# A change to a kernel

A Trainium2 kernel in Tile for eight cores. Each change is traced through the code before it is run; then its result is given, and at the end why.

## The inputs

From the reference program:

~~~python
kernel_name = 'mk_adaln_d1_jaxref_r4_9c84b6'
~~~

The reference program's inputs, by name, type and shape, before any split over the cores:

~~~text
L0_attn_X: bfloat16 [4, 512, 512]
L0_attn_W_in: bfloat16 [1536, 512]
L0_attn_b_in: bfloat16 [1536]
L0_attn_W_out: bfloat16 [512, 512]
L0_attn_b_out: bfloat16 [512]
L0_ffn_gate_w: bfloat16 [64, 512]
L0_ffn_gu_w: bfloat16 [64, 256, 512]
L0_ffn_dp_w: bfloat16 [64, 512, 128]
L0_ffn_sh_gate_w: bfloat16 [128, 512]
L0_ffn_sh_up_w: bfloat16 [128, 512]
L0_ffn_sh_down_w: bfloat16 [512, 128]
L0_ffn_sh_gate1_w: bfloat16 [1, 512]
L0_c: bfloat16 [4, 512]
L0_wmod: bfloat16 [512, 3072]
~~~

## The kernel

This version passes the check below. Lines that stand in the diff are not repeated here, as marked.

~~~python
import numpy as np
import concourse.bass as bass
import concourse.tile as tile
from concourse import mybir
F32 = mybir.dt.float32
I32 = mybir.dt.int32
BF = mybir.dt.bfloat16
ACT = mybir.ActivationFunctionType
OP = mybir.AluOpType
ALL = [list(range(8))]
def input_shard_spec():
    return {
        "L0_attn_X": (("core_a", "core_b"), "hbm", None),
        "L0_c": (("core_a", "core_b"), None),
        "L0_ffn_gu_w": (("core_a", "core_b", "hbm"), None, None),
        "L0_ffn_dp_w": (("core_a", "core_b", "hbm"), None, None),
    }
def _tables():
# ... lines 19 to 25 stand in the diff
    return rope, sel
def kernel(tc: tile.TileContext, ins: dict, outs: list) -> None:
    nc = tc.nc
    from contextlib import ExitStack
    with ExitStack() as es, nc.allow_non_contiguous_dma(reason="small permuted loads"), nc.allow_low_precision(reason="bf16 compute"):
        cst = es.enter_context(tc.sbuf_pool(name="cst", bufs=1))
        wk = es.enter_context(tc.sbuf_pool(name="wk", bufs=2))
        psp = es.enter_context(tc.psum_pool(name="ps", bufs=4))
        def ps(name, dt=F32):
            return psp.tile([128, 1024 if dt == F32 else 2048], dt, name=name, tag="ps")
        pid = nc.partition_id()
# ... lines 37 to 92 stand in the diff
        onec = cst.tile([128, 1], BF, name="onec")
        nc.gpsimd.memset(onec[:], 1.0)
        iota = cst.tile([128, 32], BF, name="iota")
        nc.gpsimd.iota(iota[:], pattern=[[1, 32]], base=1, channel_multiplier=0, allow_small_or_imprecise_dtypes=True)
        ones = cst.tile([1, 128], BF, name="ones")
# ... lines 98 to 130 stand in the diff
                nc.scalar.copy(out[:], p)
                return out
            if mode == "plus1":
                nc.vector.tensor_scalar(out[:], p, 1.0, None, op0=OP.add)
                return out
            sg = wk.tile([128, 512], F32, name="sgn", tag="w2k")
            nc.vector.tensor_scalar(sg[:], p, 0.0, 0.5, op0=OP.is_ge, op1=OP.subtract)
            nc.vector.scalar_tensor_tensor(out[:], p, 4.0, sg[:], op0=OP.mult, op1=OP.mult)
            nc.vector.scalar_tensor_tensor(out[:], out[:], 0.5, sg[:], op0=OP.max, op1=OP.mult)
            return out
        def layernorm(src):
            st = wk.tile([128, 6], F32, name="st")
            nc.vector.bn_stats(st[:], src)
            mv = wk.tile([128, 2], F32, name="mv")
            nc.vector.bn_aggr(mv[:], st[:])
            ve = wk.tile([128, 1], F32, name="ve")
            nc.vector.tensor_scalar(ve[:], mv[:, 1:2], 1e-5, None, op0=OP.add)
            rs = wk.tile([128, 1], F32, name="rs")
            nc.gpsimd.tensor_tensor(rs[:], ve[:], mhalf[:, 0:1], op=OP.pow)
            return mv, rs
        def transposes(blocks, dst, eng):
            p = ps("tp", BF)
            for i, b in enumerate(blocks):
                nc.tensor.transpose(p[:, i * 128 : i * 128 + b.shape[0]], b, ident[: b.shape[0], : b.shape[0]])
            n = len(blocks) * 128
            if eng is nc.scalar:
# ... lines 157 to 167 stand in the diff
                for t in range(2):
                    nc.tensor.transpose(p[:, ch * 256 + t * 128 : ch * 256 + t * 128 + 128], z[:, t, ch * 128 : (ch + 1) * 128], ident[:])
            for ch in range(4):
                if ch % 2:
                    nc.scalar.activation(dst[:, ch, :], p[:, ch * 256 : ch * 256 + 256], ACT.Identity, bias=modc[:, sh_j, ch : ch + 1], scale=modc[:, sc_j, ch : ch + 1])
                else:
# ... lines 174 to 188 stand in the diff
                nc.tensor.matmul(p, hT[:, ch, t * 128 : (t + 1) * 128], winT[:, m, ch, :], start=(ch == 0), stop=False)
            nc.tensor.matmul(p, ones[:], b_in[:, m * 512 : (m + 1) * 512], start=False, stop=True)
# ... lines 191 to 202 stand in the diff
            pv = proj(2, t)
            ss = wk.tile([128, 1], F32, name="ss")
            junk = wk.tile([128, 512], BF, name="junk")
            nc.scalar.activation(junk[:], pk, ACT.Square, accum_out=ss[:])
            nc.vector.tensor_scalar(ss[:], ss[:], 1e-24, None, op0=OP.max)
            rin = wk.tile([128, 1], BF, name="rin")
            nc.gpsimd.tensor_tensor(rin[:], ss[:], mhalf[:, 0:1], op=OP.pow)
            kr = wk.tile([128, 512], BF, name="kr")
            rope_apply(pk, t, kr)
            kv = wk.tile([128, 512], BF, name="kv", tag="kv")
            nc.vector.tensor_tensor(kv[:], pv, kr[:], op=OP.mult)
            nc.tensor.matmul(pa[0:1, 0:512], rin[:], kv[:], start=(t == 0), stop=(t == 1))
        a_mine = cst.tile([1, 512], F32, name="a_mine")
        nc.vector.tensor_copy(a_mine[:], pa[0:1, 0:512])
        a_all = cst.tile([8, 512], F32, name="a_all")
        with tc.collective(replica_groups=ALL, shared_outs=[a_all[:]], sems=1) as cc:
            (s0,) = cc.sems
            inc = cc.remote_dma_broadcast_einops(a_all[:], a_mine[:], remote_sem=s0, repeat="R p f -> S (R p) f")
            cc.wait_inc(s0, inc, acquire=[a_all[:]])
        pq = ps("pq", BF)
        for t in range(2):
            p = proj(0, t)
            qr = wk.tile([128, 512], BF, name="qr", tag="kv")
            rope_apply(p, t, qr)
            for ch in range(4):
                nc.tensor.transpose(pq[:, ch * 256 + t * 128 : ch * 256 + t * 128 + 128], qr[:, ch * 128 : (ch + 1) * 128], ident[:])
        woutT = cst.tile([128, 4, 512], BF, name="woutT", tag="V0")
        def wout_cols(b, ch):
# ... lines 231 to 242 stand in the diff
        acol = cst.tile([128, 4], F32, name="acol")
        nc.vector.tensor_copy(acol[:], pac[:, 0:4])
        qaT = cst.tile([128, 4, 256], BF, name="qaT")
        for ch in range(4):
            if ch % 2:
                nc.scalar.activation(qaT[:, ch, :], pq[:, ch * 256 : ch * 256 + 256], ACT.Identity, scale=acol[:, ch : ch + 1])
            else:
                nc.vector.tensor_scalar(qaT[:, ch, :], pq[:, ch * 256 : ch * 256 + 256], acol[:, ch : ch + 1], None, op0=OP.mult)
        x2 = cst.tile([128, 2, 512], F32, name="x2")
        h2 = cst.tile([128, 2, 512], BF, name="h2", tag="z1")
# ... lines 253 to 269 stand in the diff
            for t in range(2):
                nc.tensor.transpose(pz[:, ch * 256 + t * 128 : ch * 256 + t * 128 + 128], h2[:, t, ch * 128 : (ch + 1) * 128], ident[:])
        nc.vector.tensor_copy(h2T[:, 0:2, :], pz[:, 0:512].rearrange("p (c f) -> p c f", c=2))
        nc.scalar.copy(h2T[:, 2:4, :], pz[:, 512:1024].rearrange("p (c f) -> p c f", c=2))
        h2all = cst.tile([128, 8, 2, 512], BF, name="h2all", tag="T5")
        with tc.collective(replica_groups=ALL, shared_outs=[h2all[:]], sems=1) as cc:
# ... lines 276 to 310 stand in the diff
        with tc.collective(replica_groups=ALL, shared_outs=[pwR[:]], sems=1) as cc:
            (s0,) = cc.sems
            inc = cc.remote_dma_broadcast_einops(pwR[:], pwS[:], remote_sem=s0, rearrange="R (S q) f -> S q R f")
            cc.wait_inc(s0, inc, acquire=[pwR[:]])
        shT = cst.tile([128, 2, 4, 128], BF, name="shT")
        transposes([shg[:, m, ch * 128 : (ch + 1) * 128] for m in range(2) for ch in range(4)], shT[:].rearrange("p m c f -> p (m c f)"), nc.vector)
        shdT = cst.tile([128, 512], BF, name="shdT")
        transposes([shd[:, b, :] for b in range(4)], shdT[:], nc.scalar)
        pgg = ps("shps")
        for m in range(2):
            for ch in range(4):
                nc.tensor.matmul(pgg[:, m * 256 : m * 256 + 256], shT[:, m, ch, :], h2T[:, ch, :], start=(ch == 0), stop=(ch == 3))
        sact = wk.tile([128, 256], BF, name="sact", tag="rt1")
        nc.scalar.activation(sact[:], pgg[:, 0:256], ACT.Silu)
        sint = wk.tile([128, 256], BF, name="sint", tag="rt2")
        nc.vector.tensor_tensor(sint[:], pgg[:, 256:512], sact[:], op=OP.mult)
        nc.vector.tensor_scalar(shgate[:], shgate[:], 1.0, 0.5, op0=OP.add, op1=OP.mult)
        shout = cst.tile([128, 2, 512], F32, name="shout")
        for t in range(2):
# ... lines 330 to 343 stand in the diff
                o = (t * 8 + k) * 8
                nc.tensor.transpose(pd[:, o : o + 8], pwR[:].rearrange("e r (q b) -> e (r q) b", b=16)[:, :, t * 8 + k], ident[0:8, 0:8])
        wv = cst.tile([128, 2, 8, 8], BF, name="wv")
        mask = cst.tile([128, 128], BF, name="mask")
        nc.vector.tensor_scalar(mask[:], pd[:, 0:128], 0.0, None, op0=OP.is_gt)
        nc.scalar.copy(wv[:].rearrange("p t k e -> p (t k e)"), pd[:, 0:128])
        prk = ps("prk")
        nc.tensor.matmul(prk[:, 0:128], tri[:], mask[:], start=True, stop=True)
        nc.tensor.matmul(prk[0:1, 512:640], onec[:], mask[:], start=True, stop=True)
        pos = cst.tile([128, 2, 8, 8], BF, name="pos")
        nc.vector.tensor_tensor(pos[:].rearrange("p t k e -> p (t k e)"), prk[:, 0:128], mask[:], op=OP.mult)
        cmax = cst.tile([1, 16], F32, name="cmax")
        nc.vector.tensor_reduce(cmax[:], prk[0:1, 512:640].rearrange("p (b e) -> p b e", e=8), axis=mybir.AxisListType.X, op=OP.max)
        tmax = cst.tile([1, 2], I32, name="tmax")
        nc.vector.tensor_reduce(tmax[:], cmax[:].rearrange("p (t k) -> p t k", t=2), axis=mybir.AxisListType.X, op=OP.max)
        P, Pw = {}, {}
        S4 = [128, 2, 8, 32]
        def onehot(t):
            P[t] = cst.tile([128, 8, 8, 32], BF, name=f"P{t}")
            Pw[t] = cst.tile([128, 8, 8, 32], BF, name=f"Pw{t}", tag=("V0", "Pw1")[t])
            for q in range(4):
# ... lines 365 to 370 stand in the diff
            ev[0] += 1
            if ev[0] % 2:
                nc.scalar.copy(dst, src)
            else:
                nc.vector.tensor_copy(dst, src)
        xg, it, y, PwT = {}, {}, {}, {}
        recv = cst.tile([128, 2, 8, 512], BF, name="recv")
        def gather(t):
            xf = cst.tile([128, 8192], BF, name=f"xg{t}", tag=("T4", "T2")[t])
            xg[t] = xf[:].rearrange("p (c r s) -> p c r s", c=4, r=8)
            for q in range(4):
                for c2 in range(2):
                    p = ps("pgx")
                    for c in range(2):
                        ch = 2 * c2 + c
                        for h in range(2):
                            r = 2 * q + h
                            nc.tensor.matmul(p[:, c * 512 + h * 256 : c * 512 + h * 256 + 256], h2all[:, r, t, ch * 128 : (ch + 1) * 128], P[t][:, r].rearrange("p e s -> p (e s)"), start=True, stop=True)
                    evac(xg[t][:, 2 * c2 : 2 * c2 + 2, 2 * q : 2 * q + 2, :].rearrange("p c r s -> p c (r s)"), p[:].rearrange("p (c f) -> p c f", c=2))
        def gateup(t):
            it[t] = cst.tile([128, 8, 8, 32], BF, name=f"it{t}", tag=f"U{t}")
            for e2 in range(4):
                p = ps("pgu")
                for m in range(2):
                    for eo in range(2):
                        e = 2 * e2 + eo
                        for ch in range(4):
                            nc.tensor.matmul(p[:, m * 512 + eo * 256 : m * 512 + eo * 256 + 256], guT[:, e, m, ch, :], xg[t][:, ch, :, e * 32 : (e + 1) * 32], start=(ch == 0), stop=(ch == 3))
                si = wk.tile([128, 512], BF, name="si", tag="junk")
                nc.scalar.activation(si[:], p[:, 0:512], ACT.Silu)
                nc.vector.tensor_tensor(it[t][:, 2 * e2 : 2 * e2 + 2].rearrange("p e r s -> p (e r s)"), p[:, 512:1024], si[:], op=OP.mult)
        def transP(t):
            if t == 0:
                PwT["all"] = cst.tile([128, 4096], BF, name="PwT", tag="U2")
            pt_f = PwT["all"][:, t * 2048 : (t + 1) * 2048]
            PwT[t] = pt_f.rearrange("p (r h k) -> p r h k", r=8, h=2)
            for q in range(2):
                p = ps("ppt", BF)
                for r in range(4):
                    for h in range(2):
                        o = (r * 2 + h) * 128
                        nc.tensor.transpose(p[:, o : o + 128], Pw[t][:, 4 * q + r, 4 * h : 4 * h + 4, :].rearrange("p e s -> p (e s)"), ident[:])
                evac(pt_f[:, q * 1024 : (q + 1) * 1024], p[:, 0:1024])
        def down(t):
            yf = cst.tile([128, 8192], BF, name=f"y{t}", tag=("T3", "T4")[t])
            y[t] = yf[:].rearrange("p (r h f) -> p r h f", r=8, h=2)
            for r in range(8):
                p = ps("pdn")
                for h in range(2):
                    for k in range(4):
                        e = 4 * h + k
                        nc.tensor.matmul(p[32 * k : 32 * k + 32, h * 512 : (h + 1) * 512], it[t][:, e, r, :], dpT[:, e, :], start=True, stop=True, tile_position=(0, 32 * k))
                evac(y[t][:, r].rearrange("p h f -> p (h f)"), p[:])
        def combine(t):
            for q in range(4):
                p = ps("pcb")
                for rr in range(2):
                    r = 2 * q + rr
                    for h in range(2):
                        nc.tensor.matmul(p[:, rr * 512 : (rr + 1) * 512], PwT[t][:, r, h, :], y[t][:, r, h, :], start=(h == 0), stop=(h == 1))
                evac(part_f[:, t * 4096 + q * 1024 : t * 4096 + (q + 1) * 1024], p[:])
        def overflow(t):
            PE, DVE = mybir.EngineType.PE, mybir.EngineType.DVE
            cnt = nc.values_load(tmax[0:1, t : t + 1], min_val=0, max_val=128, skip_runtime_bounds_check_because="a count of at most 128 tokens")
            with tc.If(cnt > 32):
                fl = cst.tile([1, 24], F32, name="fl")
                for w in range(3):
                    nc.vector.tensor_scalar(fl[:, 8 * w : 8 * w + 8], cmax[:, t * 8 : t * 8 + 8], 32.0 * (w + 1), None, op0=OP.is_gt)
                nn = cst.tile([1, 1], I32, name="nn")
                nc.vector.tensor_reduce(nn[:], fl[:], axis=mybir.AxisListType.X, op=OP.add)
                nc.vector.tensor_tensor(fl[:], fl[:], iota[0:1, 0:24], op=OP.mult)
                li = cst.tile([1, 24], F32, name="li")
                for w in range(3):
                    nc.vector.max(li[:, 8 * w : 8 * w + 8], fl[:])
                    nc.vector.match_replace(fl[:], li[:, 8 * w : 8 * w + 8], fl[:], -1.0)
                lii = cst.tile([1, 24], I32, name="lii")
                nc.vector.tensor_scalar(lii[:], li[:], -1.0, 0.0, op0=OP.add, op1=OP.max)
                posx = cst.tile([128, 24, 8], BF, name="posx", tag="b_in")
                wx = cst.tile([128, 24, 8], BF, name="wx", tag="b_in0")
                for w in range(3):
                    nc.vector.tensor_scalar(posx[:, 8 * w : 8 * w + 8, :], pos[:, t], -32.0 * (w + 1), None, op0=OP.add)
                    nc.vector.tensor_copy(wx[:, 8 * w : 8 * w + 8, :], wv[:, t])
                nreg = nc.values_load(nn[0:1, 0:1], min_val=0, max_val=24, skip_runtime_bounds_check_because="at most 24 windows")
                with tc.For_i(0, nreg) as i:
                    ix = nc.values_load(lii[0:1, bass.ds(i, 1)], engines=[PE, DVE], min_val=0, max_val=23, skip_runtime_bounds_check_because="a window index")
                    k = ix % 8
                    pxl = cst.tile([128, 8, 32], BF, name="pxl", tag="sbB")
                    shp = [128, 8, 32]
                    flat = lambda a: a.rearrange("p e s -> p (e s)")
                    nc.vector.tensor_tensor(pxl[:], posx[:, bass.ds(ix, 1), :].rearrange("p a e -> p (a e)").unsqueeze(2).to_broadcast(shp), iota[:].unsqueeze(1).to_broadcast(shp), op=OP.is_equal)
                    pwx = cst.tile([128, 8, 32], BF, name="pwx", tag="hT")
                    nc.vector.tensor_tensor(pwx[:], pxl[:], wx[:, bass.ds(ix, 1), :].rearrange("p a e -> p (a e)").unsqueeze(2).to_broadcast(shp), op=OP.mult)
                    p = ps("ogx")
                    for ch in range(4):
                        nc.tensor.matmul(p[:, ch * 256 : (ch + 1) * 256], h2all[:, bass.ds(k, 1), t, ch * 128 : (ch + 1) * 128].rearrange("p a f -> p (a f)"), flat(pxl[:]), start=True, stop=True)
                    xo = cst.tile([128, 4, 256], BF, name="xo", tag="gaB")
                    nc.scalar.copy(xo[:].rearrange("p c f -> p (c f)"), p[:])
                    p = ps("otp", BF)
                    for h in range(2):
                        nc.tensor.transpose(p[:, h * 128 : (h + 1) * 128], pwx[:, 4 * h : 4 * h + 4, :].rearrange("p e s -> p (e s)"), ident[:])
                    pto = cst.tile([128, 2, 128], BF, name="pto", tag="qaT")
                    nc.vector.tensor_copy(pto[:].rearrange("p h f -> p (h f)"), p[:, 0:256])
                    p = ps("ogu")
                    for e in range(8):
                        for m in range(2):
                            for ch in range(4):
                                nc.tensor.matmul(p[:, m * 512 + e * 32 : m * 512 + e * 32 + 32], guT[:, e, m, ch, :], xo[:, ch, e * 32 : (e + 1) * 32], start=(ch == 0), stop=(ch == 3))
                    so = cst.tile([128, 256], BF, name="so", tag="x_sb")
                    nc.scalar.activation(so[:], p[:, 0:256], ACT.Silu)
                    io = cst.tile([128, 8, 32], BF, name="io", tag="z1")
                    nc.vector.tensor_tensor(flat(io[:]), p[:, 512:768], so[:], op=OP.mult)
                    p = ps("odn")
                    for e in range(8):
                        q = 32 * (e % 4)
                        nc.tensor.matmul(p[q : q + 32, (e // 4) * 512 : (e // 4 + 1) * 512], io[:, e, :], dpT[:, e, :], start=True, stop=True, tile_position=(0, q))
                    yo = cst.tile([128, 2, 512], BF, name="yo", tag="cbB")
                    nc.scalar.copy(yo[:].rearrange("p h f -> p (h f)"), p[:])
                    p = ps("ocb")
                    for h in range(2):
                        nc.tensor.matmul(p[:, 0:512], pto[:, h, :], yo[:, h, :], start=(h == 0), stop=(h == 1))
                    dst = part_f[:, t * 4096 : (t + 1) * 4096].rearrange("p (k f) -> p k f", k=8)[:, bass.ds(k, 1), :].rearrange("p a f -> p (a f)")
                    nc.vector.tensor_tensor(dst, p[:, 0:512], dst, op=OP.add)
        def exchange(t):
            with tc.collective(replica_groups=ALL, shared_outs=[recv[:, t]], sems=1) as cc:
# ... lines 495 to 512 stand in the diff
        gateup(1)
        transP(1)
        part_f = cst.tile([128, 8192], BF, name="part", tag="T2")
        down(0)
        combine(0)
# ... lines 518 to 531 stand in the diff
~~~

## The check

Each version is built for the chip and then run in the instruction-level simulator with its race detector on. The run must end, and the outputs must be finite and agree with the reference within bounds. A version can fail by a data race, a semaphore race, a deadlock, NaN or inf, wrong values, a read of memory that it has not written, or a refusal by the build. The simulator fills memory that was never written with NaN and refuses most reads of bytes that still belong to an earlier tile. Tile gives a tile its slot at its first write; tiles of one tag take their slots in the order in which the code first writes them, while other ready work may be reordered; a deadlock over slots is found when the kernel is built. The race detector takes semaphore waits and drains, with what follows from them, as order. Queue order serves between TensorE's matmuls and transposes, except in the row-tile case below; on another engine it does not order a compute instruction's write after an earlier compute instruction's read, whatever the distance. It also counts as data races, when nothing orders them, two engines on one PSUM bank and 32-partition quadrant, reads included; two matmuls from different row tiles of one tiling mode into one bank and quadrant; and two Pool instructions in which different Q7 cores both read or both write the same 16 partitions, the cores being counted from each operand's start partition. A wait on an engine's compute instruction covers its earlier compute instructions. Most reads of SBUF or PSUM bytes last written under another tensor's name are refused, padding included.

## Change 1, to the kernel above

~~~diff
--- before.py
+++ after.py
@@ -19,7 +19,8 @@
     inv = 1.0 / 10000.0 ** (np.arange(0, 256, 2, dtype=np.float64) / 256)
     f = np.arange(512, dtype=np.float64)[:, None] * inv[None]
     c, s = np.cos(f), np.sin(f)
-    rope = np.concatenate([c, c, -s, s], 1).astype(np.float32)
+    import ml_dtypes
+    rope = np.concatenate([c, s], 1).astype(ml_dtypes.bfloat16)
     sel = np.zeros((8, 8, 1), np.float32)
     for r in range(8):
         sel[r, 2 * (r // 2) : 2 * (r // 2) + 2] = 1
@@ -37,56 +38,63 @@
         rope_np, sel_np = _tables()
         rope_d = nc.inline_tensor(rope_np, name="rope_t")
         sel_d = nc.inline_tensor(sel_np, name="sel_t")
-        id_d = nc.inline_tensor(np.eye(128, dtype=np.float32), name="id_t")
+        wz = cst.tile([128, 512], BF, name="wz")
+        nc.vector.memset(wz[:], 0.0)
+        ident = cst.tile([128, 128], BF, name="ident")
+        nc.gpsimd.memset(ident[:], 1.0)
+        nc.gpsimd.affine_select(ident[:], ident[:], pattern=[[1, 128]], compare_op=OP.is_equal, fill=0.0, base=0, channel_multiplier=-1)
+        warm = ps("warm")
+        def keep_warm(n):
+            for _ in range(n):
+                nc.tensor.matmul(warm[:, 0:512], wz[:, 0:128], wz[:], start=True, stop=True)
+        keep_warm(28)
         x_sb = cst.tile([128, 2, 512], BF, name="x_sb")
         nc.sync.dma_start(x_sb[:], ins["L0_attn_X"][0].rearrange("(t p) d -> p t d", p=128))
         cT = cst.tile([128, 4], BF, name="cT")
         nc.scalar.dma_start(cT[:], ins["L0_c"][0].rearrange("(k p) -> p k", p=128))
-        idf = cst.tile([128, 128], F32, name="idf")
-        nc.scalar.dma_start(idf[:], id_d[:])
-        ident = cst.tile([128, 128], BF, name="ident")
-        nc.vector.tensor_copy(ident[:], idf[:])
-        wmod = []
         wmt = [cst.tile([128, 8192], BF, name="wm03", tag="T0"), cst.tile([128, 4096], BF, name="wm45", tag="T1")]
+        wmod = [wmt[j // 4][:, (j % 4) * 2048 : (j % 4 + 1) * 2048].rearrange("p (k e) -> p k e", k=4) for j in range(6)]
         win_f = cst.tile([128, 8192], BF, name="win", tag="T2")
         win = win_f[:, 0:6144].rearrange("p (b d) -> p b d", d=512)
+        W_in = ins["L0_attn_W_in"]
         def load_mod(j):
-            w = wmt[j // 4][:, (j % 4) * 2048 : (j % 4 + 1) * 2048].rearrange("p (k e) -> p k e", k=4)
-            nc.sync.dma_start(w, ins["L0_wmod"][:, j * 512 : (j + 1) * 512].rearrange("(k p) e -> p k e", p=128))
-            return w
-        W_in = ins["L0_attn_W_in"]
-        wmod.append(load_mod(0))
-        wmod.append(load_mod(1))
-        for m in (1, 2, 0):
+            nc.sync.dma_start(wmod[j], ins["L0_wmod"][:, j * 512 : (j + 1) * 512].rearrange("(k p) e -> p k e", p=128))
+        def load_win(m):
             nc.sync.dma_start(win[:, 4 * m : 4 * m + 2, :], W_in[m * 512 : m * 512 + 256].rearrange("(p two) d -> p two d", two=2))
             nc.sync.dma_start(win[:, 4 * m + 2 : 4 * m + 4, :], W_in[m * 512 + 256 : m * 512 + 512].rearrange("(b p) d -> p b d", p=128))
-        rope = cst.tile([128, 2, 512], F32, name="rope", tag="U0")
+        load_win(1)
+        load_mod(1)
+        load_mod(0)
+        load_win(2)
+        b_in0 = cst.tile([1, 1536], BF, name="b_in0")
+        nc.scalar.dma_start(b_in0[:], ins["L0_attn_b_in"][:].unsqueeze(0))
+        rope = cst.tile([128, 2, 256], BF, name="rope")
         nc.scalar.dma_start(rope[:], rope_d[bass.ds((pid % 2) * 256, 256), :].rearrange("(t p) f -> p t f", p=128))
         selp = cst.tile([8, 1], F32, name="selp")
         nc.scalar.dma_start(selp[:], sel_d[bass.ds(pid, 1)].rearrange("a p o -> (a p) o"))
-        b_in0 = cst.tile([1, 1536], BF, name="b_in0")
-        nc.scalar.dma_start(b_in0[:], ins["L0_attn_b_in"][:].unsqueeze(0))
         b_out = cst.tile([1, 512], BF, name="b_out")
         nc.scalar.dma_start(b_out[:], ins["L0_attn_b_out"][:].unsqueeze(0))
-        wmod.append(load_mod(2))
+        load_win(0)
+        load_mod(2)
         wout = cst.tile([128, 4, 512], BF, name="wout", tag="U1")
         nc.sync.dma_start(wout[:], ins["L0_attn_W_out"].rearrange("(b p) d -> p b d", p=128))
-        for j in (3, 4, 5):
-            wmod.append(load_mod(j))
+        load_mod(4)
+        load_mod(3)
         gate = cst.tile([65, 512], BF, name="gate")
         nc.sync.dma_start(gate[0:64, :], ins["L0_ffn_gate_w"][:])
         nc.sync.dma_start(gate[64:65, :], ins["L0_ffn_sh_gate1_w"][:])
+        gu_f = cst.tile([128, 8192], BF, name="gu", tag="T3")
+        gu = gu_f[:].rearrange("p (b d) -> p b d", d=512)
+        dp = cst.tile([128, 32, 128], BF, name="dp", tag="U2")
+        for e in range(0, 8, 2):
+            nc.sync.dma_start(gu[:, 2 * e : 2 * e + 4, :], ins["L0_ffn_gu_w"][e : e + 2].rearrange("e (h p) d -> p (e h) d", p=128))
         shg = cst.tile([128, 2, 512], BF, name="shg")
         nc.sync.dma_start(shg[:, 0, :], ins["L0_ffn_sh_gate_w"][:])
         nc.sync.dma_start(shg[:, 1, :], ins["L0_ffn_sh_up_w"][:])
         shd = cst.tile([128, 4, 128], BF, name="shd")
         nc.sync.dma_start(shd[:], ins["L0_ffn_sh_down_w"].rearrange("(b p) i -> p b i", p=128))
-        gu_f = cst.tile([128, 8192], BF, name="gu", tag="T3")
-        gu = gu_f[:].rearrange("p (b d) -> p b d", d=512)
-        dp = cst.tile([128, 32, 128], BF, name="dp", tag="U2")
-        for e in range(0, 8, 2):
-            nc.sync.dma_start(gu[:, 2 * e : 2 * e + 4, :], ins["L0_ffn_gu_w"][e : e + 2].rearrange("e (h p) d -> p (e h) d", p=128))
         nc.sync.dma_start(dp[:], ins["L0_ffn_dp_w"].rearrange("e (b p) i -> p (e b) i", p=128))
+        load_mod(5)
         tri = cst.tile([128, 128], BF, name="tri")
         nc.gpsimd.memset(tri[:], 1.0)
         nc.gpsimd.affine_select(tri[:], tri[:], pattern=[[1, 128]], compare_op=OP.is_ge, fill=0.0, base=0, channel_multiplier=-1)
@@ -98,33 +106,28 @@
         nc.gpsimd.memset(ones[:], 1.0)
         mhalf = cst.tile([128, 2], F32, name="mhalf")
         nc.gpsimd.memset(mhalf[:], -0.5)
-        b_in = cst.tile([1, 1536], BF, name="b_in")
-        for m in (0, 1, 2):
-            nc.vector.tensor_copy(
-                b_in[:, m * 512 : m * 512 + 256].rearrange("p (two f) -> p two f", two=2),
-                b_in0[:, m * 512 : m * 512 + 256].rearrange("p (f two) -> p two f", two=2),
-            )
-            nc.vector.tensor_copy(b_in[:, m * 512 + 256 : m * 512 + 512], b_in0[:, m * 512 + 256 : m * 512 + 512])
         th = cst.tile([128, 4], F32, name="th")
         nc.scalar.activation(th[:], cT[:], ACT.Tanh, scale=0.5)
         nc.vector.scalar_tensor_tensor(th[:], th[:], 1.0, cT[:], op0=OP.add, op1=OP.mult)
-        sc = cst.tile([128, 4], BF, name="sc")
-        nc.vector.tensor_scalar(sc[:], th[:], 0.5, None, op0=OP.mult)
-        scb = cst.tile([128, 4, 128], BF, name="scb")
-        nc.vector.tensor_copy(scb[:], sc[:].unsqueeze(2).to_broadcast([128, 4, 128]))
+        nc.vector.tensor_scalar(th[:], th[:], 0.5, None, op0=OP.mult)
+        sc = cst.tile([128, 2, 4], BF, name="sc")
+        nc.vector.tensor_copy(sc[:, 0, :], th[:])
+        nc.vector.tensor_tensor(sc[:, 1, :], th[:], sc[:, 0, :], op=OP.subtract)
+        scb = cst.tile([128, 8, 128], BF, name="scb")
+        nc.gpsimd.tensor_copy(scb[:], sc[:].rearrange("p a k -> p (a k)").unsqueeze(2).to_broadcast([128, 8, 128]))
         modc = cst.tile([128, 6, 4], F32, name="modc")
         def mod_cols(js, plus1):
             p = ps("modps")
             for n, j in enumerate(js):
                 for ch in range(4):
                     for k in range(4):
-                        nc.tensor.matmul(p[:, n * 4 + ch : n * 4 + ch + 1], wmod[j][:, k, ch * 128 : (ch + 1) * 128], sc[:, k : k + 1], start=(k == 0), stop=(k == 3))
+                        nc.tensor.matmul(p[:, n * 4 + ch : n * 4 + ch + 1], wmod[j][:, k, ch * 128 : (ch + 1) * 128], sc[:, 0, k : k + 1], start=(k == 0), stop=(k == 3))
             for n, j in enumerate(js):
                 nc.vector.tensor_scalar(modc[:, j, :], p[:, n * 4 : n * 4 + 4], 1.0 if j in plus1 else 0.0, None, op0=OP.add)
         def mod_bcast(j, name, mode="clamp"):
             p = ps("modb")
-            for k in range(4):
-                nc.tensor.matmul(p[:, 0:512], scb[:, k, :], wmod[j][:, k, :], start=(k == 0), stop=(k == 3))
+            for k in range(8):
+                nc.tensor.matmul(p[:, 0:512], scb[:, k, :], wmod[j][:, k % 4, :], start=(k == 0), stop=(k == 7))
             p = p[:, 0:512]
             out = cst.tile([128, 512], F32, name=name)
             if mode == "raw":
@@ -157,11 +160,28 @@
                 nc.scalar.copy(dst, p[:, :n])
             else:
                 eng.tensor_copy(dst, p[:, :n])
+        winT_f = cst.tile([128, 8192], BF, name="winT", tag="T4")
+        winT = winT_f[:, 0:6144].rearrange("p (m c e) -> p m c e", m=3, c=4)
+        def win_T(m):
+            for c2 in range(2):
+                transposes(
+                    [win[:, 4 * m + b, ch * 128 : (ch + 1) * 128] for ch in (2 * c2, 2 * c2 + 1) for b in range(4)],
+                    winT[:, m, 2 * c2 : 2 * c2 + 2, :],
+                    nc.vector if c2 else nc.scalar,
+                )
+        win_T(1)
         z1 = cst.tile([128, 2, 512], BF, name="z1", tag="z1")
         for t in range(2):
             mv, rs = layernorm(x_sb[:, t, :])
             nc.vector.tensor_scalar(z1[:, t, :], x_sb[:, t, :], mv[:, 0:1], rs[:], op0=OP.subtract, op1=OP.mult)
         mod_cols([0, 1], [1])
+        b_in = cst.tile([1, 1536], BF, name="b_in")
+        for m in (1, 2, 0):
+            nc.gpsimd.tensor_copy(
+                b_in[:, m * 512 : m * 512 + 256].rearrange("p (two f) -> p two f", two=2),
+                b_in0[:, m * 512 : m * 512 + 256].rearrange("p (f two) -> p two f", two=2),
+            )
+            nc.gpsimd.tensor_copy(b_in[:, m * 512 + 256 : m * 512 + 512], b_in0[:, m * 512 + 256 : m * 512 + 512])
         def norm_T(z, sc_j, sh_j, dst):
             p = ps("zT", BF)
             for ch in range(4):
@@ -174,15 +194,8 @@
                     nc.vector.tensor_scalar(dst[:, ch, :], p[:, ch * 256 : ch * 256 + 256], modc[:, sc_j, ch : ch + 1], modc[:, sh_j, ch : ch + 1], op0=OP.mult, op1=OP.add)
         hT = cst.tile([128, 4, 256], BF, name="hT")
         norm_T(z1, 1, 0, hT)
-        winT_f = cst.tile([128, 8192], BF, name="winT", tag="T4")
-        winT = winT_f[:, 0:6144].rearrange("p (m c e) -> p m c e", m=3, c=4)
-        for m in (1, 2, 0):
-            for c2 in range(2):
-                transposes(
-                    [win[:, 4 * m + b, ch * 128 : (ch + 1) * 128] for ch in (2 * c2, 2 * c2 + 1) for b in range(4)],
-                    winT[:, m, 2 * c2 : 2 * c2 + 2, :],
-                    nc.vector if c2 else nc.scalar,
-                )
+        win_T(2)
+        win_T(0)
         def proj(m, t):
             p = ps("qkv")[:, 0:512]
             for ch in range(4):
@@ -191,12 +204,13 @@
             return p
         def rope_apply(p, t, dst):
             t1 = wk.tile([128, 256], BF, name="rt1")
-            nc.vector.tensor_tensor(t1[:], p[:, 0:256], rope[:, t, 0:256], op=OP.mult)
+            cc_, ss_ = rope[:, t, 0:128], rope[:, t, 128:256]
+            nc.vector.tensor_tensor(t1[:].rearrange("p (two f) -> p two f", two=2), p[:, 0:256].rearrange("p (two f) -> p two f", two=2), cc_.unsqueeze(1).to_broadcast([128, 2, 128]), op=OP.mult)
             t2 = wk.tile([128, 256], BF, name="rt2")
-            nc.vector.tensor_tensor(t2[:, 0:128], p[:, 128:256], rope[:, t, 256:384], op=OP.mult)
-            nc.vector.tensor_tensor(t2[:, 128:256], p[:, 0:128], rope[:, t, 384:512], op=OP.mult)
+            nc.vector.tensor_tensor(t2[:].rearrange("p (two f) -> p two f", two=2), p[:, 0:256].rearrange("p (two f) -> p two f", two=2), ss_.unsqueeze(1).to_broadcast([128, 2, 128]), op=OP.mult)
+            nc.vector.tensor_tensor(dst[:, 0:128], t1[:, 0:128], t2[:, 128:256], op=OP.subtract)
             nc.scalar.copy(dst[:, 256:512], p[:, 256:512])
-            nc.vector.tensor_tensor(dst[:, 0:256], t1[:], t2[:], op=OP.add)
+            nc.vector.tensor_tensor(dst[:, 128:256], t1[:, 128:256], t2[:, 0:128], op=OP.add)
         pa = ps("pa")
         for t in range(2):
             pk = proj(1, t)
@@ -231,12 +245,27 @@
             if ch < 2:
                 return wout[:, b, 0:256].rearrange("p (f two) -> p f two", two=2)[:, :, ch]
             return wout[:, b, ch * 128 : (ch + 1) * 128]
+        gaB = mod_bcast(2, "gaB")
         for c2 in range(2):
-            transposes([wout_cols(b, ch) for ch in (2 * c2, 2 * c2 + 1) for b in range(4)], woutT[:, 2 * c2 : 2 * c2 + 2, :], nc.vector if c2 else nc.scalar)
-        gaB = mod_bcast(2, "gaB")
+            p = ps("wtp", BF)
+            for n in range(8):
+                nc.tensor.transpose(p[:, n * 128 : (n + 1) * 128], wout_cols(n % 4, 2 * c2 + n // 4), ident[:])
+            nc.vector.tensor_tensor(woutT[:, 2 * c2 : 2 * c2 + 2, :], p[:, 0:1024].rearrange("p (c f) -> p c f", c=2), gaB[:].unsqueeze(1).to_broadcast([128, 2, 512]), op=OP.mult)
+        xg = cst.tile([128, 2, 512], F32, name="xg")
+        for t in range(2):
+            p = ps("pxg")[:, 0:512]
+            nc.tensor.matmul(p, ones[:], b_out[:], start=True, stop=False)
+            for ch in range(4):
+                nc.tensor.matmul(p[:, ch * 128 : (ch + 1) * 128], hT[:, ch, t * 128 : (t + 1) * 128], ident[:], start=False, stop=(ch == 3))
+            nc.vector.tensor_tensor(xg[:, t, :], p, gaB[:], op=OP.mult)
+            nc.gpsimd.tensor_tensor(xg[:, t, :], xg[:, t, :], x_sb[:, t, :], op=OP.add)
         cbB = mod_bcast(4, "cbB", "plus1")
         sbB = mod_bcast(3, "sbB", "raw")
-        gbB = mod_bcast(5, "gbB")
+        gateT = cst.tile([128, 4, 65], BF, name="gateT")
+        pg = ps("pg", BF)
+        for ch in range(4):
+            nc.tensor.transpose(pg[:, ch * 66 : ch * 66 + 65], gate[:, ch * 128 : (ch + 1) * 128], ident[0:65, 0:65])
+        nc.scalar.copy(gateT[:], pg[:, 0:264].rearrange("p (c f) -> p c f", c=4)[:, :, 0:65])
         pac = ps("pac")
         for ch in range(4):
             nc.tensor.matmul(pac[:, ch : ch + 1], a_all[0:8, ch * 128 : (ch + 1) * 128], selp[:], start=True, stop=True)
@@ -253,17 +282,21 @@
         for t in range(2):
             p = ps("py")[:, 0:512]
             for ch in range(4):
-                nc.tensor.matmul(p, qaT[:, ch, t * 128 : (t + 1) * 128], woutT[:, ch, :], start=(ch == 0), stop=False)
-            nc.tensor.matmul(p, ones[:], b_out[:], start=False, stop=False)
-            for ch in range(4):
-                nc.tensor.matmul(p[:, ch * 128 : (ch + 1) * 128], hT[:, ch, t * 128 : (t + 1) * 128], ident[:], start=False, stop=(ch == 3))
-            tmp = wk.tile([128, 512], F32, name="ytmp", tag="w2k")
-            nc.vector.tensor_tensor(tmp[:], p, gaB[:], op=OP.mult)
-            nc.vector.tensor_tensor(x2[:, t, :], tmp[:], x_sb[:, t, :], op=OP.add)
+                nc.tensor.matmul(p, qaT[:, ch, t * 128 : (t + 1) * 128], woutT[:, ch, :], start=(ch == 0), stop=(ch == 3))
+            nc.vector.tensor_tensor(x2[:, t, :], p, xg[:, t, :], op=OP.add)
             mv, rs = layernorm(x2[:, t, :])
             zt = wk.tile([128, 512], F32, name="zt", tag="w2k")
             nc.vector.scalar_tensor_tensor(zt[:], x2[:, t, :], mv[:, 0:1], cbB[:], op0=OP.subtract, op1=OP.mult)
             nc.vector.scalar_tensor_tensor(h2[:, t, :], zt[:], rs[:], sbB[:], op0=OP.mult, op1=OP.add)
+        gbB = mod_bcast(5, "gbB")
+        guT_f = cst.tile([128, 8192], BF, name="guT", tag="T0")
+        guT = guT_f[:].rearrange("p (e m c f) -> p e m c f", e=8, m=2, c=4)
+        dpT_f = cst.tile([128, 4096], BF, name="dpT", tag="T1")
+        dpT = dpT_f[:].rearrange("p (e f) -> p e f", e=8)
+        for e in range(8):
+            transposes([gu[:, 2 * e + m, ch * 128 : (ch + 1) * 128] for m in range(2) for ch in range(4)], guT[:, e].rearrange("p m c f -> p (m c f)"), nc.scalar)
+        for e in range(0, 8, 2):
+            transposes([dp[:, 4 * e + b, :] for b in range(8)], dpT[:, e : e + 2, :].rearrange("p e f -> p (e f)"), nc.scalar)
         h2T = cst.tile([128, 4, 256], BF, name="h2T")
         pz = ps("h2Tp", BF)
         for ch in range(4):
@@ -276,35 +309,37 @@
             (s0,) = cc.sems
             inc = cc.remote_dma_broadcast_einops(h2all[:].rearrange("p k t f -> p k (t f)"), h2[:].rearrange("p t f -> p (t f)"), remote_sem=s0, repeat="R (k q) f -> S (R q) k f", sizes={"q": 16})
             cc.wait_inc(s0, inc, acquire=[h2all[:]])
-        gateT = cst.tile([128, 4, 65], BF, name="gateT")
-        pg = ps("pg", BF)
-        for ch in range(4):
-            nc.tensor.transpose(pg[:, ch * 66 : ch * 66 + 65], gate[:, ch * 128 : (ch + 1) * 128], ident[0:65, 0:65])
-        nc.vector.tensor_copy(gateT[:], pg[:, 0:264].rearrange("p (c f) -> p c f", c=4)[:, :, 0:65])
         shgate = cst.tile([128, 2], F32, name="shgate")
+        pl = ps("pl")
+        for t in range(2):
+            for ch in range(4):
+                nc.tensor.matmul(pl[:, t * 512 : t * 512 + 65], h2T[:, ch, t * 128 : (t + 1) * 128], gateT[:, ch, :], start=(ch == 0), stop=(ch == 3))
+        pl2 = pl[:].rearrange("p (t f) -> p t f", t=2)
+        T2 = range(2)
+        lg = wk.tile([128, 2, 64], F32, name="lg")
+        nc.vector.tensor_copy(lg[:], pl2[:, :, 0:64])
+        m8 = wk.tile([128, 2, 8], F32, name="m8")
+        for t in T2:
+            nc.vector.max(m8[:, t], lg[:, t])
+        nm = wk.tile([128, 2], F32, name="nm")
+        nc.vector.tensor_scalar(nm[:], m8[:, :, 0], -1.0, None, op0=OP.mult)
+        ex = wk.tile([128, 2, 64], F32, name="ex")
+        for t in T2:
+            nc.scalar.activation(ex[:, t], lg[:, t], ACT.Exp, bias=nm[:, t : t + 1])
+        nc.scalar.activation(shgate[:], pl2[:, :, 64], ACT.Tanh, scale=0.5)
+        rep = wk.tile([128, 2, 64], F32, name="rep")
+        for t in T2:
+            nc.vector.match_replace(rep[:, t], m8[:, t], lg[:, t], -3.0e38)
+        num = wk.tile([128, 2, 64], F32, name="num")
+        den = wk.tile([128, 2], F32, name="den")
+        for t in T2:
+            nc.vector.scalar_tensor_tensor(num[:, t], rep[:, t], -2.9e38, ex[:, t], op0=OP.is_lt, op1=OP.mult, accum_out=den[:, t : t + 1])
+        nc.vector.reciprocal(den[:], den[:])
+        wt = wk.tile([128, 2, 64], BF, name="wt")
         pwT = ps("pwT", BF)
-        for t in range(2):
-            pl = ps("pl")
-            for ch in range(4):
-                nc.tensor.matmul(pl[:, 0:65], h2T[:, ch, t * 128 : (t + 1) * 128], gateT[:, ch, :], start=(ch == 0), stop=(ch == 3))
-            lg = wk.tile([128, 64], F32, name="lg")
-            nc.vector.tensor_copy(lg[:], pl[:, 0:64])
-            nc.scalar.activation(shgate[:, t : t + 1], pl[:, 64:65], ACT.Tanh, scale=0.5)
-            m8 = wk.tile([128, 8], F32, name="m8")
-            nc.vector.max(m8[:], lg[:])
-            nm = wk.tile([128, 1], F32, name="nm")
-            nc.vector.tensor_scalar(nm[:], m8[:, 0:1], -1.0, None, op0=OP.mult)
-            ex = wk.tile([128, 64], F32, name="ex")
-            nc.scalar.activation(ex[:], lg[:], ACT.Exp, bias=nm[:])
-            rep = wk.tile([128, 64], F32, name="rep")
-            nc.vector.match_replace(rep[:], m8[:], lg[:], -3.0e38)
-            num = wk.tile([128, 64], F32, name="num")
-            den = wk.tile([128, 1], F32, name="den")
-            nc.vector.scalar_tensor_tensor(num[:], rep[:], -2.9e38, ex[:], op0=OP.is_lt, op1=OP.mult, accum_out=den[:])
-            nc.vector.reciprocal(den[:], den[:])
-            wt = wk.tile([128, 64], BF, name="wt")
-            nc.vector.tensor_scalar(wt[:], num[:], den[:], None, op0=OP.mult)
-            nc.tensor.transpose(pwT[0:64, t * 128 : (t + 1) * 128], wt[:], ident[:])
+        for t in T2:
+            nc.vector.tensor_scalar(wt[:, t], num[:, t], den[:, t : t + 1], None, op0=OP.mult)
+            nc.tensor.transpose(pwT[0:64, t * 128 : (t + 1) * 128], wt[:, t], ident[:])
         pwS = cst.tile([64, 256], BF, name="pwS")
         nc.vector.tensor_copy(pwS[:].rearrange("p (q t k) -> p t k q", q=16, t=2), pwT[0:64, 0:256].rearrange("p (t k q) -> p t k q", t=2, q=16))
         pwR = cst.tile([8, 8, 256], BF, name="pwR")
@@ -330,14 +365,6 @@
             p = ps("psh")[:, 0:512]
             nc.tensor.matmul(p, sint[:, t * 128 : (t + 1) * 128], shdT[:], start=True, stop=True)
             nc.vector.tensor_scalar(shout[:, t, :], p, shgate[:, t : t + 1], None, op0=OP.mult)
-        guT_f = cst.tile([128, 8192], BF, name="guT", tag="T0")
-        guT = guT_f[:].rearrange("p (e m c f) -> p e m c f", e=8, m=2, c=4)
-        dpT_f = cst.tile([128, 4096], BF, name="dpT", tag="T1")
-        dpT = dpT_f[:].rearrange("p (e f) -> p e f", e=8)
-        for e in range(8):
-            transposes([gu[:, 2 * e + m, ch * 128 : (ch + 1) * 128] for m in range(2) for ch in range(4)], guT[:, e].rearrange("p m c f -> p (m c f)"), nc.vector if e % 2 else nc.scalar)
-        for e in range(0, 8, 2):
-            transposes([dp[:, 4 * e + b, :] for b in range(8)], dpT[:, e : e + 2, :].rearrange("p e f -> p (e f)"), nc.vector if e % 4 else nc.scalar)
         pd = ps("pd", BF)
         for t in range(2):
             for k in range(8):
@@ -365,6 +392,8 @@
                 nc.vector.tensor_tensor(
                     P[t][:, 2 * q : 2 * q + 2], pos[:, t, 2 * q : 2 * q + 2, :].unsqueeze(3).to_broadcast(S4), iota[:].unsqueeze(1).unsqueeze(1).to_broadcast(S4), op=OP.is_equal
                 )
+        def onehot_w(t):
+            for q in range(4):
                 nc.gpsimd.tensor_tensor(Pw[t][:, 2 * q : 2 * q + 2], P[t][:, 2 * q : 2 * q + 2], wv[:, t, 2 * q : 2 * q + 2, :].unsqueeze(3).to_broadcast(S4), op=OP.mult)
         ev = [0]
         def evac(dst, src):
@@ -495,18 +524,34 @@
                 (s0,) = cc.sems
                 inc = cc.remote_dma_broadcast_einops(recv[:, t], part_f[:, t * 4096 : (t + 1) * 4096].rearrange("p (k f) -> p k f", k=8), remote_sem=s0, rearrange="R (S q) k f -> S (k q) R f", sizes={"q": 16})
                 cc.wait_inc(s0, inc, acquire=[recv[:, t]])
-        fin = cst.tile([128, 1024], BF, name="fin")
+        fin = cst.tile([128, 2, 512], BF, name="fin")
+        every = [None, None]
         def final(t):
             p = ps("pc")[:, 0:512]
             for r in range(8):
                 nc.tensor.matmul(p, ident[:], recv[:, t, r, :], start=(r == 0), stop=(r == 7))
             acc = wk.tile([128, 512], F32, name="acc", tag="w2k")
-            nc.vector.tensor_tensor(acc[:], p, shout[:, t, :], op=OP.add)
-            nc.vector.tensor_tensor(acc[:], acc[:], gbB[:], op=OP.mult)
-            nc.vector.tensor_tensor(fin[:, t * 512 : (t + 1) * 512], acc[:], x2[:, t, :], op=OP.add)
+            nc.vector.tensor_tensor(acc[:], p, gbB[:], op=OP.mult)
+            nc.vector.tensor_tensor(fin[:, t, :], acc[:], shout[:, t, :], op=OP.add)
+        def spread(t):
+            if t == 0:
+                every[0] = cst.tile([128, 2, 8, 512], BF, name="every", tag="T3")
+            ev_ = every[0][:, t]
+            with tc.collective(replica_groups=ALL, shared_outs=[ev_], sems=1) as cc:
+                (s0,) = cc.sems
+                inc = cc.remote_dma_broadcast_einops(ev_, fin[:, t, :], remote_sem=s0, repeat="R p f -> S p R f")
+                cc.wait_inc(s0, inc, acquire=[ev_])
+            o = outs[0].rearrange("b (s t p) d -> t p (b s) d", s=2, t=2)[t]
+            nc.sync.dma_start(o[:, 0:4], ev_[:, 0:4])
+            nc.scalar.dma_start(o[:, 4:8], ev_[:, 4:8])
+        for t in range(2):
+            nc.gpsimd.tensor_tensor(shout[:, t, :], shout[:, t, :], gbB[:], op=OP.mult)
+            nc.gpsimd.tensor_tensor(shout[:, t, :], shout[:, t, :], x2[:, t, :], op=OP.add)
         onehot(0)
+        onehot_w(0)
         gather(0)
         onehot(1)
+        onehot_w(1)
         gather(1)
         gateup(0)
         transP(0)
@@ -518,14 +563,10 @@
         overflow(0)
         exchange(0)
         down(1)
+        final(0)
+        spread(0)
         combine(1)
         overflow(1)
         exchange(1)
-        final(0)
         final(1)
-        every = cst.tile([128, 8, 1024], BF, name="every", tag="T5")
-        with tc.collective(replica_groups=ALL, shared_outs=[every[:]], sems=1) as cc:
-            (s0,) = cc.sems
-            inc = cc.remote_dma_broadcast_einops(every[:], fin[:], remote_sem=s0, repeat="R p f -> S p R f")
-            cc.wait_inc(s0, inc, acquire=[every[:]])
-        nc.sync.dma_start(outs[0].rearrange("b (s t p) d -> p (b s t) d", s=2, t=2), every[:].rearrange("p r (t d) -> p (r t) d", t=2))
+        spread(1)
~~~

### Trace

1. Hunks in order.
 - `_tables`: rope becomes bf16 `[c, s]`, 256 columns.
 - Preamble: `wz` and PSUM tile `warm` are new, `ident` is built on Pool, `idf` goes. `rope` becomes `[128, 2, 256]` BF and leaves tag U0; loads are reordered.
 - Modulation: `sc` becomes `[128, 2, 4]`, `scb` `[128, 8, 128]`; `mod_bcast` runs eight matmuls.
 - `win_T` is split; `b_in` is copied on Pool; `rope_apply` is rewritten.
 - `woutT` is scaled by `gaB`; a new `xg` `[128, 2, 512]` F32 appears; `gateT` and the `guT`/`dpT` transposes move earlier.
 - Gating is batched over t (`pl`, `lg`, `ex`, `rep`, `num`, `wt` double).
 - `onehot_w` is split off; `final` and `spread` work per t; `every` moves from T5 to T3.

2. Rope. With p = [x1, x2], t1 = [x1c, x2c] and t2 = [x1s, x2s]. `dst[:, 0:128]` = t1[0:128] - t2[128:256] = x1c - x2s. `dst[:, 128:256]` = x2c + x1s. The old table with -s gives the same pair. The DMA is bf16 to bf16, so HWDGE does not cast.

3. Does the scale split keep `mod_bcast` right? `sc[:, 0]` is th in bf16 and `sc[:, 1]` the residual. k = 0..3 takes `wmod[j][:, k]`, and k = 4..7 takes the same weights with the residual, in one group with `start=(k == 0)`, `stop=(k == 7)`. This is a more exact sum; nothing is lost.

4. Attention output. Old: (y + b_out + h) * gaB + x. New: `xg` = (b_out + h) * gaB + x, and y comes from woutT with column f multiplied by gaB[f]. `gaB` is the same on every partition, so scaling the free index f scales the output column. In `pxg`, the `ones`/`b_out` matmul starts over all 512 columns and four 128-column matmuls accumulate. The Pool add touches only SBUF. The later `xg, it, y, PwT = {}, ...` rebinds the Python name after the last read of the tile in `x2`. This closes.

5. Gating. `pl` puts t = 0 at columns 0..64 and t = 1 at 512..576, one bank each, so neither start clears the other. `pl2[:, :, 64]` is `[128, 2]`, matching `shgate`. `den[:, t : t + 1]` gets its own accumulator per t. `pwT` is first written after `pl`.

6. Tail algebra. `shout` becomes shout * gbB + x2 before `final`, and `final` adds p * gbB. This equals (p + shout) * gbB + x2.

7. Slots. T0: `wm03` is last read by `sbB` (j = 3), coded before `guT`. T1: `wm45` is last read by `gbB` (j = 5), coded just above `dpT`. T3: gu, y0, every; `combine(0)`, the last reader of y0, stands before `spread(0)`, and `y1` is on T4. U0 now holds only `it0`. PSUM has four two-bank slots; while `pq` is held, the others (`qkv`, `wtp`, `pxg`, `modb`, `pg`, `pac`) rotate with a reader each. `warm` has no reader and is done after 28 matmuls. No cycle shows.

8. Output DMA. `outs[0]` viewed `t p (b s) d` at t, rank r = 2b + s, rows s*256 + t*128 + p. Splitting 0:4 and 4:8 over two queues writes disjoint rows. The collectives come in the same order on each core: exchange 0, spread 0, exchange 1, spread 1.

9. Does it still fit? The Trainium skill's SBUF page gives about 208 KiB usable per partition, that is 212,992 bytes. The growth: `xg` 4096, `wz` 1024, `scb` +1024, `rope` 1024 outside U0 (U0 stays 4096 for `it0`), the gating tiles in `wk` with two buffers each, minus `idf` 512. The total can be formed, so it is added up, with small tiles rounded to 32 bytes.
 - T0, T2, T3, T4, T5 at 16384 and T1 at 8192: 90,112.
 - U0, U1 at 4096, U2 at 8192: 106,496.
 - V0, Pw1, P0, P1 at 4096: 122,880. `recv` 16384: 139,264.
 - `wz` 1024, `ident` 256, `x_sb` 2048, `cT` 32, `b_in0` 3072, `rope` 1024, `selp` 32, `b_out` 1024, `gate` 1024, `shg` 2048, `shd` 1024: 151,872.
 - `tri` 256, `onec` 32, `iota` 64, `ones` 256, `mhalf` 32, `th` 32, `sc` 32, `scb` 2048, `modc` 96: 154,720.
 - z1 2048, `b_in` 3072, `hT` 2048, `a_mine` and `a_all` 4096, four broadcast tiles 8192: 174,176.
 - `xg` 4096, `gateT` 544, `acol` 32, `qaT` 2048, `x2` 4096, `h2T` 2048, `shgate` 32: 187,072.
 - `pwS` 512, `pwR` 4096, `shT` 2048, `shdT` 1024, `shout` 4096: 198,848.
 - `wv`, `mask`, `pos` 768, `cmax` and `tmax` 96, `fin` 2048, overflow's `fl`, `nn`, `li`, `lii` 320: 202,080. The other overflow tiles ride on larger tags.

10. The `wk` pool, two buffers: w2k 4096, `st`/`mv`/`ve`/`rs` 256, rt1 and rt2 2048, `ss`/`rin` 128, junk 2048, `kr` 2048, kv 2048: 12,672, running to 214,752. Gating: `lg`, `ex`, `rep`, `num` 1024 each, `wt` 512, `m8` 128, `nm` 64, `den` 64: 4864. Total 219,616 bytes, 6,624 above 212,992.

11. Check against the earlier version by the same count: minus 4096, 1024, 1024, 1024 and 2368 of gating, plus 512 for `idf`, gives 210,592. That lies 2,400 below the limit, so the count agrees with its passing. The change adds about 9 KB and frees no tag: T5 still holds `h2all`, and T3 was already 16384. Rounding can only raise the figure; unrounded small tiles would save a few hundred bytes. Even without the whole gating growth it would be 217,248.

12. Weighing. Values, slots and orders traced above close. The space sum does not: pools reserve bufs slots per tag at the largest tile, and their sum exceeds the usable partition whatever the schedule. The remaining doubt is whether the builder applies exactly the 16 KiB carveout; 224 KiB without it would hold the total. The forecast is a refusal by the build for lack of SBUF space.

Verdict before the run: the build refuses it (chance of passing: 30 in 100).

### Result

The version was refused by the build.

~~~text
ValueError: Not enough space for pool "wk" with 17.125 kb per partition, max_allocated=0 in MemoryType.SB. There was 10.5 kb per partition left
Pool allocated at kernel.py:43
~~~

## Trying a fix

Steps 9 and 10 found it: `wk` asks 17.125 KB, their 17,536 bytes, and 10.5 KB is left, so 6.625 KB, 6,784 bytes, must go. Early tiles can share tags whose owners are first written after their last reads; this keeps every computation.

~~~diff
--- before.py
+++ after.py
@@ -39,5 +39,5 @@
         rope_d = nc.inline_tensor(rope_np, name="rope_t")
         sel_d = nc.inline_tensor(sel_np, name="sel_t")
-        wz = cst.tile([128, 512], BF, name="wz")
+        wz = cst.tile([128, 512], BF, name="wz", tag="Pw1")
         nc.vector.memset(wz[:], 0.0)
         ident = cst.tile([128, 128], BF, name="ident")
@@ -67,7 +67,7 @@
         load_mod(0)
         load_win(2)
-        b_in0 = cst.tile([1, 1536], BF, name="b_in0")
+        b_in0 = cst.tile([1, 1536], BF, name="b_in0", tag="V0")
         nc.scalar.dma_start(b_in0[:], ins["L0_attn_b_in"][:].unsqueeze(0))
-        rope = cst.tile([128, 2, 256], BF, name="rope")
+        rope = cst.tile([128, 2, 256], BF, name="rope", tag="U0")
         nc.scalar.dma_start(rope[:], rope_d[bass.ds((pid % 2) * 256, 256), :].rearrange("(t p) f -> p t f", p=128))
         selp = cst.tile([8, 1], F32, name="selp")
@@ -252,5 +252,5 @@
                 nc.tensor.transpose(p[:, n * 128 : (n + 1) * 128], wout_cols(n % 4, 2 * c2 + n // 4), ident[:])
             nc.vector.tensor_tensor(woutT[:, 2 * c2 : 2 * c2 + 2, :], p[:, 0:1024].rearrange("p (c f) -> p c f", c=2), gaB[:].unsqueeze(1).to_broadcast([128, 2, 512]), op=OP.mult)
-        xg = cst.tile([128, 2, 512], F32, name="xg")
+        xg = cst.tile([128, 2, 512], F32, name="xg", tag="T5")
         for t in range(2):
             p = ps("pxg")[:, 0:512]
~~~

`xg` saves 4096, `rope` 1024, `wz` 1024, and `b_in0` 2688, since `wx` keeps 384 under the old tag: 8832 against 6784 needed. Each tile is read out before `h2all`, `it0`, `Pw1` or `woutT` is written, so no slot cycle appears. The new risk is peers' writes into `h2all` over `xg`, which the collective's readiness should order. A fault that the refusal hid is the larger doubt. Chance of passing: 77 in 100.

The patched version passed the check.

The run confirms that the four shared tags close the shortage and bring no refusal, race or wrong value in the simulator; it was not run on a chip. The patch cures the fault for the check and keeps the change's computation. It gives up possible overlap: `h2all`, `it0`, `Pw1` and `woutT` now wait for the last uses of `xg`, `rope`, `wz` and `b_in0`. No tag was tested alone.

## Why change 1 failed

Rule, from the message: pool `wk` must fit in what `cst` leaves of each partition. A tag reserves `bufs` slots of its largest tile, even when its tiles are never live together with another tag's. By the trace's count less the bytes it missed, the earlier kernel had about 2,240 bytes free, protected by smaller gating tiles, by an `scb` of half the size, by `rope` in U0, and by having no `xg` or `wz`.

On a chip. The build refuses this version, so no program exists and nothing reaches a chip.

The trace in hindsight. Steps 9 and 10 decided it and reached the real cause. Step 10's "6,624 above 212,992" is false: the message gives 6,784, so 160 bytes of `cst` or of the limit went uncounted, and the printed code does not show which.

Step 10's "Total 219,616 bytes" and step 11's "217,248" miss the same 160 if they belong to `cst`. Step 11's "2,400 below the limit" is off by the same 160: 9,024 of growth less 6,784 missing leaves 2,240. Step 11's "frees no tag" is false: `idf`'s own tag goes, 512 bytes, which the same step counts. Step 9's "ride on larger tags" is false for `xo` and `yo`: both equal their 2,048-byte tags `gaB` and `cbB`.

The result settles step 12's doubt about the carveout: the room was too small. The values and orders of steps 2 to 8 first ran in the patched version, which passed with them.

To carry over. When a change adds or enlarges SBUF tiles in any pool, or moves them between tags, add up every tag at its largest tile times its buffers for all SBUF pools open at the same time, and compare the sum with the usable partition size. A tile moved out of a shared tag saves nothing if another tile still sets that tag's size.
